# A change to a kernel

A Trainium2 kernel in raw Bass. Each change is traced through the code before it is run; then its result is given, and at the end why.

## The inputs

From the reference program:

~~~python
kernel_name = 'mk_seq_preln_d4_jaxref_r8_19bf1b'
~~~

The reference program's inputs, by name, type and shape:

~~~text
L0_attn_hidden_states: float32 [4, 1024, 128]
L0_attn_Wq: float32 [128, 128]
L0_attn_bq: float32 [128]
L0_attn_Wk: float32 [128, 128]
L0_attn_bk: float32 [128]
L0_attn_Wv: float32 [128, 128]
L0_attn_bv: float32 [128]
L0_attn_Wo: float32 [128, 128]
L0_attn_bo: float32 [128]
L0_ffn_gate_w: float32 [8, 128]
L0_ffn_w_up: float32 [8, 384, 128]
L0_ffn_w_down: float32 [8, 128, 192]
L0_ffn_sg_gate: float32 [192, 128]
L0_ffn_sg_up: float32 [192, 128]
L0_ffn_sg_down: float32 [128, 192]
L1_attn_w_qkv: float32 [384, 128]
L1_attn_w_o: float32 [128, 128]
L1_ffn_router_w: float32 [8, 128]
L1_ffn_W1: float32 [8, 128, 512]
L1_ffn_b1: float32 [8, 512]
L1_ffn_W2: float32 [8, 512, 128]
L1_ffn_b2: float32 [8, 128]
L2_attn_W_in: float32 [128, 512]
L2_attn_conv_w: float32 [256, 4]
L2_attn_conv_b: float32 [256]
L2_attn_W_x: float32 [256, 96]
L2_attn_W_dt: float32 [64, 256]
L2_attn_b_dt: float32 [256]
L2_attn_A_log: float32 [256, 16]
L2_attn_D: float32 [256]
L2_attn_W_out: float32 [256, 128]
L2_ffn_Wg: float32 [16, 128]
L2_ffn_W1: float32 [16, 128, 128]
L2_ffn_W2: float32 [16, 64, 128]
L2_ffn_Ws1: float32 [128, 256]
L2_ffn_Ws2: float32 [128, 128]
L3_attn_Win: float32 [128, 768]
L3_attn_conv_w: float32 [256, 4]
L3_attn_conv_b: float32 [256]
L3_attn_Wx: float32 [256, 192]
L3_attn_Wdt: float32 [64, 256]
L3_attn_bdt: float32 [256]
L3_attn_A_log: float32 [256, 128]
L3_attn_D: float32 [256]
L3_attn_ln_g: float32 [256]
L3_attn_ln_b: float32 [256]
L3_attn_Wout: float32 [256, 128]
L3_attn_res_scale: float32 [1]
L3_ffn_W_fc: float32 [512, 128]
L3_ffn_W_proj: float32 [128, 512]
~~~

## The kernel

This version passes the check below. Parts that the changes do not touch are left out, as marked.

~~~python
from contextlib import ExitStack
import numpy as np
import concourse.bass as bass
from concourse import mybir
from concourse.alu_op_type import AluOpType as ALU
ACT = mybir.ActivationFunctionType
F32 = mybir.dt.float32
BF16 = mybir.dt.bfloat16
AX = mybir.AxisListType
P = 128
BATCH, SEQ = 4, 1024
TOK = BATCH * SEQ
CH = 512
NCH = TOK // CH
# ... lines 15 to 25 left out
class Stage:
    def __init__(self, nc, name):
        self.nc, self.name, self.ctx, self.sems = nc, name, ExitStack(), []
# ... lines 29 to 31 left out
        for sem in self.sems:
            self.nc.sync.sem_clear(sem)
        self.ctx.close()
    def sb(self, name, shape, dt=F32):
        return self.ctx.enter_context(self.nc.sbuf_tensor(f"{self.name}_{name}", shape, dt))
    def ps(self, name, shape, dt=F32):
        return self.ctx.enter_context(self.nc.psum_tensor(f"{self.name}_{name}", shape, dt))
    def sem(self, name):
        self.sems.append(self.ctx.enter_context(self.nc.semaphore(f"{self.name}_{name}")))
        return self.sems[-1]
class Weights:
    def __init__(self, nc, g, name, items, at=0):
        self.here = g.ctx.enter_context(nc.semaphore(f"{name}_here"))
        self.tiles, self.moves = {}, []
        for key, shape, source in items:
            size = int(np.prod(shape[1:]))
            flat = g.area[0:shape[0], at:at + size]
            names = "abc"[:len(shape) - 1]
            sizes = dict(zip(names[1:], shape[2:]))
            self.tiles[key] = flat if len(shape) == 2 else flat.rearrange(f"p ({' '.join(names)}) -> p {' '.join(names)}", **sizes)
            self.moves.append((self.tiles[key], source))
            at += size
        self.end, self.all = at, 16 * len(items)
    def load(self, sp):
        for tile, source in self.moves:
            sp.dma_start(tile, source, allow_slow_non_contiguous=True).then_inc(self.here, 16)
def chunk(c):
# ... lines 59 to 66 stand in the diff
            self.sq, small = room
        else:
# ... lines 69 to 111 stand in the diff
    def scalar(self, act):
        def square(c):
# ... lines 114 to 120 stand in the diff
            act.activation(self.log[m][rows, :], self.var_ps[m][rows, :], ACT.Ln, bias=self.g.eps[rows, :]).then_inc(self.log_done, 1)
            act.wait_ge(self.log_done, m + 1)
            act.activation(self.inv[m][rows, :], self.log[m][rows, :], ACT.Exp, scale=-0.5).then_inc(self.inv_done, 1)
# ... lines 124 to 141 stand in the diff
    with Stage(nc, "load") as s:
        xin, over = s.sb("xin", [P, NT, P]), s.sb("over", [P, P])
        ps = s.ps("ps", [P, NCH, CH])
# ... lines 145 to 151 stand in the diff
            @block.sync
            def _(sp):
                sp.dma_start(g.ident[:, :], ident).then_inc(const_in, 16)
                for i in range(4):
# ... lines 156 to 159 left out
            def _(pool):
                pool.memset(g.eps[:, :], EPS).then_inc(ready, 1)
                pool.memset(g.ones[:, :], 1.0).then_inc(ready, 1)
                pool.memset(g.mean[:, :], 1.0 / P).then_inc(ready, 1)
                pool.memset(over[:, :], 1.0 / P).then_inc(ready, 1)
                pool.wait_ge(ready, 4)
                pool.wait_ge(const_in, 16)
                pool.tensor_tensor(g.centre[:, :], g.ident[:, :], over[:, :], ALU.subtract).then_inc(ready, 1)
                pool.tensor_copy(g.ident_b[:, :], g.ident[:, :]).then_inc(ready, 1)
                pool.wait_ge(ready, 6)
            @block.tensor
            def _(pe):
                pe.wait_ge(const_in, 16)
                pe.wait_ge(ready, 6)
                for t in range(NT):
                    if t % q == 0:
                        pe.wait_ge(x_in[t // q], 16)
                    mm = pe.transpose(ps[:, t // 4, (t % 4) * P:(t % 4 + 1) * P], xin[:, t, :], g.ident[:, :])
# ... lines 178 to 185 left out
            def _(act):
                act.wait_ge(ready, 6)
                norm.scalar(act)
            @block.vector
            def _(dve):
                for c in range(NCH):
                    dve.wait_ge(turned, c + 1)
                    dve.tensor_copy(g.xT[:, c * CH:(c + 1) * CH], ps[:, c, :]).then_inc(copied, 1)
                dve.wait_ge(copied, NCH)
                norm.vector(dve)
def pair_norm_stage(nc, g, name, tiles, gain):
    src = dst = tiles
    k = len(tiles)
    with Stage(nc, name) as s:
# ... lines 200 to 202 left out
        ps = s.ps("ps", [P, 8, CH])
        bank = lambda i: ps[:, i, :]
        mean_ps, var_ps = [bank(i) for i in range(3)], [bank(3), bank(4)]
        spread = [[bank(i) for i in (5, 6, 7, 0)], [bank(i) for i in (1, 2, 3, 4)]]
        w_ready, mean_ready, centred, squared = (s.sem(x) for x in ("w_ready", "mean_ready", "centred", "squared"))
        var_ready, log_done, inv_done, inv_spread, scaled, table = (
            s.sem(x) for x in ("var_ready", "log_done", "inv_done", "inv_spread", "scaled", "table"))
        cols = lambda c: slice(c * CH, (c + 1) * CH)
        group = lambda q: slice(32 * q, 32 * q + 32)
        with nc.Block() as block:
# ... lines 213 to 216 left out
            def _(pe):
                def mean(c):
                    if c >= 3:
                        pe.wait_ge(centred, k * (c - 2))
# ... lines 221 to 223 left out
                def variance(m):
                    pe.wait_ge(squared, 4 * k * (m + 1))
                    for i in range(k):
                        for q in range(4):
                            mm = pe.matmul(var_ps[m][group(q), :], mean_w[:, 0:32], sq[:, i, cols(4 * m + q)],
                                           start=i == 0, stop=i == k - 1)
                    mm.then_inc(var_ready, 1)
                def broadcast(m):
                    pe.wait_ge(inv_done, m + 1)
                    if m == 0:
                        pe.wait_ge(centred, k * 7)
                    else:
                        pe.wait_ge(centred, k * NCH)
                    for q in range(4):
                        mm = pe.matmul(spread[m][q], g.ident[group(q), 32 * q:32 * q + 1].to_broadcast([32, P]),
                                       inv[group(q), m, :], start=True, stop=True)
                    mm.then_inc(inv_spread, 1)
# ... lines 241 to 250 left out
            def _(dve):
                def scale(m):
                    dve.wait_ge(inv_spread, m + 1)
                    for q in range(4):
                        for i in range(k):
                            x = dst[i][:, cols(4 * m + q)]
                            dve.scalar_tensor_tensor(out=x, in0=x, scalar=gain.tiles["lg"][:, i:i + 1],
                                                     in1=spread[m][q], op0=ALU.mult, op1=ALU.mult).then_inc(scaled, 1)
                for c in range(NCH):
                    dve.wait_ge(mean_ready, c + 1)
                    for i in range(k):
                        dve.tensor_tensor(dst[i][:, cols(c)], src[i][:, cols(c)], mean_ps[c % 3], ALU.subtract).then_inc(centred, 1)
                dve.wait_ge(centred, k * NCH)
# ... lines 264 to 266 left out
                dve.wait_ge(scaled, k * NCH)
            @block.scalar
            def _(act):
                def square(c):
                    for i in range(k):
                        act.wait_ge(centred, k * c + i + 1)
                        act.activation(sq[:, i, cols(c)], dst[i][:, cols(c)], ACT.Square).then_inc(squared, 1)
                def inverse_root(m):
                    act.wait_ge(var_ready, m + 1)
                    act.activation(log[:, m, :], var_ps[m], ACT.Ln, bias=g.eps[:, :]).then_inc(log_done, 1)
                    act.wait_ge(log_done, m + 1)
                    act.activation(inv[:, m, :], log[:, m, :], ACT.Exp, scale=-0.5).then_inc(inv_done, 1)
# ... lines 279 to 286 left out
def store_stage(nc, g, out):
    with Stage(nc, "store") as s:
        y = s.sb("y", [P, NT, P])
        ps = s.ps("ps", [P, NCH, CH])
        turned, copied, stored = s.sem("turned"), s.sem("copied"), s.sem("stored")
# ... lines 292 to 318 left out
def qkv_stage(nc, g, name, w, vsb, stacks, tiles, stored, first_here, rope, ahead):
    qst, kst = tiles
    ITEMS = 2 * NCH
    with Stage(nc, name) as s:
# ... lines 323 to 327 left out
        ps, v_ps = s.ps("ps", [P, 6, CH]), s.ps("v", [P, 2, CH])
# ... lines 329 to 331 left out
        cols = lambda c: slice(c * CH, (c + 1) * CH)
        per = 2 if rope else 1
        bank = lambda k, r: ps[:, 2 * (k % 3) + r, :] if rope else ps[:, k % 6, :]
        hi, mid, lo = (lambda k, i=i: part[:, k % 4, i[k % 2], :] for i in (HI, MID, LO))
        with nc.Block() as block:
# ... lines 337 to 380 left out
            def _(pe):
# ... lines 382 to 390 left out
                for k in range(ITEMS):
# ... lines 392 to 395 left out
                    for r, n in enumerate((("wq", "wqr"), ("wk", "wkr"))[k % 2][:per]):
                        pe.matmul(bank(k, r), wt[n][:, :], g.xn[:, cols(k // 2)], start=True, stop=True).then_inc(prod, 1)
# ... lines 398 to 440 left out
            def _(act):
                def high(k):
# ... lines 443 to 448 left out
                    act.copy(hi(k), full[:, k % 4, :] if rope else bank(k, 0)).then_inc(hi_done, 1)
                def middle(k):
                    act.wait_ge(rest_done, k + 1)
                    act.copy(mid(k), rest[:, k % 4, :]).then_inc(mid_done, 1)
# ... lines 453 to 459 left out
def attention_stage(nc, g, name, vsb, stacks, tiles, stored, first_here, w, den, rden, scale, factor, after, blank):
    with Stage(nc, name) as s:
# ... lines 462 to 472 left out
        st = s.ps("st", [P, 3, CH])
        s1 = s.ps("s1", [P, 2, 2, CH])
        av = s.ps("av", [P, CH])
# ... lines 476 to 486 left out
        s1_moved, pool_step, moved_used = s.sem("s1_moved"), s.sem("pool_step"), s.sem("moved_used")
        LEVELS = 4
        moved = g.area[:, 4608:4608 + 2 * CH].rearrange("p (h t) -> p h t", t=CH)
# ... lines 490 to 496 stand in the diff
        own = lambda cut: cut - (cut > OFF)
        EARLY, LATE = (BATCH - 1) * PAIRS * 4, (NPAIR - 1) * 4
        by_chunk = rden.rearrange("(b h f) t -> b f h t", b=BATCH, f=2)
        cols = lambda c: slice(c * CH, (c + 1) * CH)
        with nc.Block() as block:
# ... lines 502 to 569 left out
            def _(sp):
# ... lines 571 to 579 left out
                def result(b, hp):
                    sp.wait_ge(evac, PAIRS * b + hp + 1)
                    for gr in range(4):
                        r = (2 * hp + gr // 2) * HD
                        sp.dma_start(g.xn[r:r + HD, chunk(2 * b + gr % 2)],
# ... lines 585 to 764 left out
            def _(dve):
# ... lines 766 to 812 left out
                def scale_ctx(c):
                    dve.wait_ge(inv_here[c], 16 if c < NCH - 2 else 48)
                    dve.tensor_tensor(g.xn[:, cols(c)], g.xn[:, cols(c)], rb[:, c, :], ALU.mult).then_inc(ctx_ready, 1)
                def add(c):
                    x, projected = g.xT[:, cols(c)], s1[:, c % 4 // 2, c % 2, :]
                    dve.wait_ge(proj_ready, c + 1)
                    if bo is None:
                        dve.scalar_tensor_tensor(out=x, in0=projected, scalar=factor, in1=x,
                                                 op0=ALU.mult, op1=ALU.add).then_inc(added, 1)
                    else:
                        dve.scalar_tensor_tensor(out=x, in0=projected, scalar=bo[:, :], in1=x,
                                                 op0=ALU.add, op1=ALU.add).then_inc(added, 1)
# ... lines 825 to 843 left out
                dve.wait_ge(added, NCH)
                norm.vector(dve)
def attention(nc, g, name, qkv, out, rope, scale, factor, ahead, after, blank=None):
# ... lines 847 to 849 left out
    stored = [g.ctx.enter_context(nc.semaphore(f"{name}_stored{u}")) for u in range(4)]
    first_here = g.ctx.enter_context(nc.semaphore(f"{name}_first_here"))
    with ExitStack() as kept:
        vsb = kept.enter_context(nc.sbuf_tensor(f"{name}_v", [P, NT, P], F32))
        tiles = [[kept.enter_context(nc.sbuf_tensor(f"{name}_{x}st{u}", [P, SEQ], BF16)) for u in range(4)] for x in "qk"]
# ... lines 855 to 866 left out
class Logits:
    def __init__(self, s, gate, e, banks=None):
        self.gate, self.e = gate, e
        self.gate32, self.rows = s.sb("gate32", [P, 32]), s.sb("gate_rows", [P, 2, CH])
        self.row_ps, self.tok_ps = banks or (s.ps("gate_row", [P, 2, CH]), s.ps("gate_tok", [P, 2, CH]))
        self.padded, self.rows_ready, self.rows_copied, self.logits = (
            s.sem(x) for x in ("padded", "rows_ready", "rows_copied", "logits"))
# ... lines 874 to 877 left out
    def multiply(self, pe, g, between=lambda: None):
        pe.wait_ge(self.padded, 2)
        for m in range(2):
            for q in range(4):
                c = 4 * m + q
                mm = pe.matmul(self.row_ps[32 * q:32 * q + 32, m, :], self.gate32[:, :], g.xn[:, c * CH:(c + 1) * CH],
# ... lines 884 to 891 left out
    def copy_rows(self, act):
        for m in range(2):
            act.wait_ge(self.rows_ready, m + 1)
            act.copy(self.rows[:, m, :], self.row_ps[:, m, :]).then_inc(self.rows_copied, 1)
# ... lines 896 to 903 left out
def mixture_stage(nc, g, name, route, w):
    E = 16
    wide, units = [P, NT, E], 8 * NCH
    with Stage(nc, name) as s:
# ... lines 908 to 912 left out
        held_g, held_u = s.sb("held_g", [P, NCH, CH]), s.sb("held_u", [P, NCH, CH])
        sg, h1, h = s.sb("sg", [P, 2, CH]), s.sb("h1", [P, 5, CH]), s.sb("h", [P, 4, CH])
        share, shared = s.sb("share", [P, 6, CH]), s.sb("shared", [P, 2, CH])
        ps = s.ps("ps", [P, 8, CH])
        gp, up, tps, yp = ps[:, 0:2, :], ps[:, 2:4, :], ps[:, 4:6, :], ps[:, 6:8, :]
# ... lines 918 to 921 left out
        comb_ready, turn_done, turn_copied = s.sem("comb_ready"), s.sem("turn_done"), [s.sem(f"turn_copied{i}") for i in range(2)]
        sent, share_in = [s.sem(f"sent{i}") for i in range(2)], [s.sem(f"share_in{u}") for u in range(6)]
        held_ready, held_done, shared_done = s.sem("held_ready"), s.sem("held_done"), s.sem("shared_done")
# ... lines 925 to 931 stand in the diff
                             turned[32 * j:32 * j + E, half, :].rearrange("r (c p) -> r c p", p=P)).then_inc(sent[half], 16)
        with nc.Block() as block:
            @block.sync
# ... lines 935 to 956 left out
            def _(pe):
                def hold(c):
                    if c >= 2:
                        pe.wait_ge(held_done, 2 * (c - 1))
                    pe.matmul(gp[:, c % 2, :], wg[:, 8, :], g.xn[:, cols(c)], start=True, stop=True)
                    pe.matmul(up[:, c % 2, :], wu[:, 8, :], g.xn[:, cols(c)], start=True, stop=True).then_inc(held_ready, 1)
                def widen(j):
# ... lines 964 to 968 left out
                    pe.matmul(gp[:, j % 2, :], wg[:, t, :], g.xn[:, cols(c)], start=True, stop=True).then_inc(g_ready, 1)
                    if j >= 2:
                        pe.wait_ge(h1_done, j - 1)
                    pe.matmul(up[:, j % 2, :], wu[:, t, :], g.xn[:, cols(c)], start=True, stop=True).then_inc(u_ready, 1)
# ... lines 973 to 1005 left out
            def _(dve):
# ... lines 1007 to 1011 left out
                def first(j):
                    c = j // 8
                    if j % 8 == 0:
# ... lines 1015 to 1017 left out
                        dve.tensor_tensor(shared[:, c % 2, :], held_g[:, c, :], held_u[:, c, :], ALU.mult).then_inc(shared_done, 1)
# ... lines 1019 to 1059 left out
            def _(act):
                def hold(c):
                    act.wait_ge(held_ready, c + 1)
                    act.activation(held_g[:, c, :], gp[:, c % 2, :], ACT.Silu).then_inc(held_done, 1)
                    act.copy(held_u[:, c, :], up[:, c % 2, :]).then_inc(held_done, 1)
# ... lines 1065 to 1091 left out
class Blank:
    PER = 3
    def __init__(self, nc, ctx, zero):
        self.zero = zero
        self.zeroed, self.cleared = (ctx.enter_context(nc.semaphore("f0_" + n)) for n in ("zeroed", "cleared"))
        self.sent = nc.dram_tensor("f0_sent", [PICK_SLOTS, PICK_WIDE], F32, kind="Internal").ap()
        self.by_row = self.sent.rearrange("(i p) d -> p i d", p=P)
        self.all = 16 * (PICK_SLOTS // P // self.PER)
# ... lines 1100 to 1105 left out
class Picked:
    def __init__(self, nc, ctx, blank):
        make = lambda n, shape, dt=F32: ctx.enter_context(nc.sbuf_tensor("f0_" + n, shape, dt))
        self.rows = make("rows", [P, 2 * NT * PICK_WIDE])
        self.slot = make("slot", [P, 2 * NT], mybir.dt.int32)
        self.ends, self.block_k = make("ends", [P, 8]), make("block_k", [P, PICK_BLOCKS])
        self.sent, self.blank = blank.sent, blank
        self.back = nc.dram_tensor("f0_back", [2 * TOK + PICK_SLOTS, P], F32, kind="Internal").ap()
def pick_stage(nc, g, name, w, picked):
    e, most = 8, TOK // PICK_BLOCK
    wide, both = [P, NT, e], [P, 2 * NT, e]
    n_rows = PICK_SLOTS // P
    with Stage(nc, name) as s:
# ... lines 1119 to 1131 left out
        step, turned, copied = (s.sem(x) for x in ("step", "turned", "copied"))
# ... lines 1133 to 1135 left out
        with nc.Block() as block:
# ... lines 1137 to 1149 left out
            def _(pe):
# ... lines 1151 to 1153 left out
                for t in range(NT):
                    if t % 4 == 0 and t >= 8:
                        pe.wait_ge(copied, 2 * (t // 4 - 1))
# ... lines 1157 to 1214 left out
            def _(act):
                found.copy_rows(act)
                def take(c):
                    act.wait_ge(turned, c + 1)
                    for r in range(2):
                        act.copy(rows[:, r, 4 * c:4 * c + 4, 0:P],
                                 tps[:, c % 2, :].rearrange("p (t d) -> p t d", d=P)).then_inc(copied, 1)
# ... lines 1222 to 1242 left out
def pick_glu_stage(nc, g, name, w, picked, ahead):
# ... lines 1244 to 1246 left out
    with Stage(nc, name) as s:
# ... lines 1248 to 1257 left out
        xp, za, zb = s.ps("xp", [P, 2, CH]), s.ps("za", [P, 2, CH]), s.ps("zb", [P, 2, CH])
        rp = s.ps("rp", [P, 2, CH])
        kept = lambda x: g.ctx.enter_context(nc.semaphore(f"{name}_{x}"))
        scattered, r_sent = kept("scattered"), [kept(f"r_sent{u}") for u in range(3)]
        s_ready, s_silu, s_h, s_y, s_added = (s.sem(x) for x in ("s_ready", "s_silu", "s_h", "s_y", "s_added"))
        step, known, w_copied = s.sem("step"), s.sem("known"), s.sem("w_copied")
        x_here, tails_taken = [s.sem(f"x_here{i}") for i in range(4)], s.sem("tails_taken")
# ... lines 1265 to 1271 stand in the diff
        with nc.Block() as block:
            @block.gpsimd
            def _(pool):
                rows = picked.rows[:, :].rearrange("p (t d) -> p t d", d=PICK_WIDE)
# ... lines 1276 to 1301 left out
            def _(pe):
                def shared_up(c):
                    for t in range(2):
                        if c >= 1:
                            pe.wait_ge(s_h, 2 * (c - 1) + t + 1)
                        pe.matmul(za[:, t, :], shared[:, t, :], g.xn[:, cols(c)], start=True, stop=True)
                        pe.matmul(zb[:, t, :], shared[:, 2 + t, :], g.xn[:, cols(c)], start=True, stop=True).then_inc(s_ready, 1)
                def shared_down(c):
                    if c >= 2:
                        pe.wait_ge(s_added, c - 1)
                    for t in range(2):
                        pe.wait_ge(s_h, 2 * c + t + 1)
                        mm = pe.matmul(xp[:, c % 2, :], shared[:, 4 + t, :], h1[:, t, :], start=t == 0, stop=t == 1)
                    mm.then_inc(s_y, 1)
                def turn_x(i):
# ... lines 1317 to 1320 left out
                    for j in range(wide):
                        mm = pe.transpose(xp[:, i % 2, j * P:(j + 1) * P], xs[:, (i // 3) % 4, wide * (i % 3) + j, 0:P],
                                          g.ident[:, :])
                    mm.then_inc(x_turned, 1)
                def up(i):
# ... lines 1326 to 1330 left out
                    pe.matmul(za[:, i % 2, 0:PICK_BLOCK], wb[:, i % ring, 0:P], x, start=True, stop=True)
                    pe.matmul(za[:, i % 2, PICK_BLOCK:CH], wb[:, i % ring, 2 * P:3 * P], x, start=True, stop=True).then_inc(z_ready, 1)
                    pe.matmul(zb[:, i % 2, 0:PICK_BLOCK], wb[:, i % ring, P:2 * P], x, start=True, stop=True).then_inc(z_ready, 1)
                def down(i):
# ... lines 1335 to 1337 left out
                    for j in range(wide):
                        rows = rp[:, i % 2, j * P:(j + 1) * P]
# ... lines 1340 to 1358 left out
                banks = [za[:, 0, :], za[:, 1, :], zb[:, 0, :], zb[:, 1, :]]
                for c in range(NCH):
                    if c % 2 == 0:
                        pe.wait_ge(got_here[c // 2], 32)
                    if c >= 4:
                        pe.wait_ge(o_added, c - 3)
# ... lines 1365 to 1375 left out
            def _(act):
                for c in range(NCH):
                    for t in range(2):
# ... lines 1379 to 1381 left out
                        act.activation(sg1[:, t, :], za[:, t, :], ACT.Silu).then_inc(s_silu, 1)
                def take_weights(i):
# ... lines 1384 to 1386 left out
                    act.copy(wb[:, i % ring, :], own[:, bass.ds(first, per_expert)]).then_inc(w_copied, 1)
# ... lines 1388 to 1391 left out
                for i in range(PICK_BLOCKS):
# ... lines 1393 to 1395 left out
                    act.activation(sg1[:, i % 2, 0:PICK_BLOCK], za[:, i % 2, 0:PICK_BLOCK], ACT.Silu).then_inc(silu_done, 1)
                    act.activation(sg3[:, i % 2, :], za[0:64, i % 2, PICK_BLOCK:CH], ACT.Silu).then_inc(silu_done, 1)
# ... lines 1398 to 1401 left out
            def _(dve):
# ... lines 1403 to 1412 left out
                def shared_add(c):
                    dve.wait_ge(s_y, c + 1)
                    dve.tensor_tensor(g.xT[:, cols(c)], g.xT[:, cols(c)], xp[:, c % 2, :], ALU.add).then_inc(s_added, 1)
# ... lines 1416 to 1463 left out
                banks = [za[:, 0, :], za[:, 1, :], zb[:, 0, :], zb[:, 1, :]]
# ... lines 1465 to 1470 left out
BLOCK = 256
# ... lines 1472 to 1474 left out
class Routed:
    def __init__(self, nc, ctx):
        make = lambda n, shape, dt=F32: ctx.enter_context(nc.sbuf_tensor("f1_" + n, shape, dt))
        self.rows, self.slot = make("rows", [P, NT, WIDE]), make("slot", [P, NT], mybir.dt.int32)
        self.expert = make("expert", [P, BLOCKS], mybir.dt.int32)
        self.ends, self.block_k = make("ends", [P, 8]), make("block_k", [P, BLOCKS])
        self.b1, self.b2 = make("b1c", [P, BLOCKS, 4]), make("b2c", [P, BLOCKS])
        self.sent = nc.dram_tensor("f1_sent", [SLOTS, WIDE], F32, kind="Internal").ap()
        self.back = nc.dram_tensor("f1_back", [TOK + SLOTS, P], F32, kind="Internal").ap()
def top1_stage(nc, g, name, w, routed):
    e, bits = 8, 14
    wide = [P, NT, e]
    with Stage(nc, name) as s:
# ... lines 1488 to 1506 left out
        step, turned, copied = (s.sem(x) for x in ("step", "turned", "copied"))
# ... lines 1508 to 1513 left out
        with nc.Block() as block:
# ... lines 1515 to 1653 left out
            def _(act):
# ... lines 1655 to 1657 left out
                for c in range(NCH):
                    act.wait_ge(turned, c + 1)
                    act.copy(routed.rows[:, 4 * c:4 * c + 4, 0:P],
                             tps[:, c % 2, :].rearrange("p (t d) -> p t d", d=P)).then_inc(copied, 1)
def expert_stage(nc, g, name, w, routed, ahead):
    per, wide = 4, BLOCK // P
    groups = [range(i, min(i + 3, BLOCKS)) for i in range(0, BLOCKS, 3)]
    with Stage(nc, name) as s:
# ... lines 1666 to 1675 left out
        xp, yr_ps = s.ps("xp", [P, 2, CH]), s.ps("yr_ps", [P, 2, CH])
        yp, rp = yr_ps[:, 0, 0:BLOCK], yr_ps[:, 1, 0:BLOCK]
        zp = s.ps("zp", [P, 4, CH])
        kept = lambda x: g.ctx.enter_context(nc.semaphore(f"{name}_{x}"))
        scattered, x_here = kept("scattered"), [s.sem(f"x_here{i}") for i in range(len(groups))]
        x_turned, x_copied = s.sem("x_turned"), s.sem("x_copied")
        z_ready, relu_done, y_ready, y_copied = (s.sem(x) for x in ("z_ready", "relu_done", "y_ready", "y_copied"))
        r_turned, r_copied = s.sem("r_turned"), s.sem("r_copied")
# ... lines 1684 to 1690 stand in the diff
        back = routed.back[0:TOK, :].rearrange("(t p) d -> p t d", p=P)
        at = lambda i: (slice((i % 2) * BLOCK, (i % 2 + 1) * BLOCK))
        with nc.Block() as block:
            @block.gpsimd
# ... lines 1695 to 1730 left out
            def _(pe):
                def turn_x(i):
# ... lines 1733 to 1736 left out
                    for j in range(wide):
                        mm = pe.transpose(xp[:, i % 2, j * P:(j + 1) * P], xs[:, wide * i + j, 0:P], g.ident[:, :])
                    mm.then_inc(x_turned, 1)
                def up(i):
# ... lines 1741 to 1744 left out
                    for t in range(per):
                        pe.matmul(zp[:, 2 * (i % 2) + t // 2, at(t)], wu[:, i % 4, t * P:(t + 1) * P], xt[:, i % 2, :],
# ... lines 1747 to 1756 left out
                def turn_y(i):
# ... lines 1758 to 1760 left out
                    for j in range(wide):
                        mm = pe.transpose(rp[:, j * P:(j + 1) * P], y[:, i % 2, j * P:(j + 1) * P], g.ident[:, :])
# ... lines 1763 to 1773 left out
                for c in range(NCH):
                    pe.wait_ge(got_here[c], 16)
                    if c >= 4:
                        pe.wait_ge(o_added, c - 3)
                    for j in range(4):
                        mm = pe.transpose(zp[:, c % 4, j * P:(j + 1) * P], got[:, 4 * c + j, :], g.ident[:, :])
# ... lines 1780 to 1786 left out
            def _(act):
                def rows(i):
# ... lines 1789 to 1791 left out
                    act.copy(yr[:, i % 3, :, :], rp.rearrange("p (j d) -> p j d", d=P)).then_inc(r_copied, 1)
# ... lines 1793 to 1806 left out
            def _(dve):
# ... lines 1808 to 1829 left out
                def take_x(i):
# ... lines 1831 to 1833 left out
                    dve.tensor_copy(xt[:, i % 2, :], xp[:, i % 2, 0:BLOCK]).then_inc(x_copied, 1)
# ... lines 1835 to 1868 left out
        cols = lambda c: slice(c * CH, (c + 1) * CH)
# ... lines 1870 to 1950 left out
def mamba_dt_stage(nc, g, name, w, xs, dt, bcs, ahead):
    with Stage(nc, name) as s:
# ... lines 1953 to 1958 left out
        xp, vp = s.ps("xp", [96, 2, CH]), s.ps("vp", [P, 3, 2, CH])
# ... lines 1960 to 1965 left out
        cols = lambda c: slice(c * CH, (c + 1) * CH)
        sums_on_pool = lambda c: c % 2 == 0
        with nc.Block() as block:
# ... lines 1969 to 2003 left out
            def _(act):
                def take(c):
                    act.wait_ge(x_ready, c + 1)
                    act.copy(dtl[0:64, cols(c)], xp[0:64, c % 2, :]).then_inc(low_copied, 1)
                    act.copy(bcs[0:32, cols(c)], xp[64:96, c % 2, :]).then_inc(hi_done, 1)
# ... lines 2009 to 2036 left out
            def _(dve):
                for c in range(NCH):
                    dve.wait_ge(hi_done, c + 1)
                    st = lambda i: dve.wait_ge(bc_step, 4 * c + i)
                    if c >= 1:
                        st(0)
                    dve.tensor_tensor(rest[:, :], xp[64:96, c % 2, :], bcs[0:32, cols(c)], ALU.subtract).then_inc(bc_step, 1)
                    st(1)
                    dve.tensor_copy(mid[:, :], rest[:, :]).then_inc(bc_step, 1)
                    st(2)
# ... lines 2047 to 2065 left out
def mamba_scan_stage(nc, g, name, w, xs, dt, bcs, z_dram, ahead):
    with Stage(nc, name) as s:
# ... lines 2068 to 2074 left out
        hc = g.xn[:, :].rearrange("p (k t) -> p k t", t=SEQ)
        dtx, zb = s.sb("dtx", [P, 2, SEQ]), s.sb("zb", [P, 2, SEQ])
        bps, cps, yps = s.ps("bps", [P, 2, 2, CH]), s.ps("cps", [P, 2, CH]), s.ps("yps", [P, 2, CH])
        (sel_ready, a_exp, a_ready, b_ready, c_ready, c_copied, da_done, dtx_done, dbx_done, scan_done,
         hc_done, acc_done, y_used, gated, o_ready, added) = (s.sem(x) for x in (
             "sel_ready", "a_exp", "a_ready", "b_ready", "c_ready", "c_copied", "da_done", "dtx_done",
             "dbx_done", "scan_done", "hc_done", "acc_done", "y_used", "gated", "o_ready", "added"))
        z_in = [s.sem(f"z_in{u}") for u in range(2)]
        zs = z_dram.rearrange("(x p) t -> p x t", p=P)
        both = lambda ps: ps.rearrange("p f t -> p (f t)")
# ... lines 2085 to 2092 stand in the diff
                for weights in ahead:
                    weights.load(sp)
                for q in range(SEGS):
                    if q >= 2:
                        sp.wait_ge(gated, q - 1)
                    sp.dma_start(zb[:, q % 2, :], zs[:, q % 2, span(q)]).then_inc(z_in[q % 2], 16)
            @block.tensor
            def _(pe):
                def accumulate(k):
# ... lines 2102 to 2105 left out
                    for f in range(2):
                        mm = pe.matmul(yps[:, f, :], g.ident[:, :], hc[:, k % 4, f * CH:(f + 1) * CH],
                                       start=n == 0, stop=n == NS - 1)
                    mm.then_inc(acc_done, 1)
                def project(c):
                    pe.wait_ge(gated, 2 * (c // 2) + 2)
                    if c >= 6:
                        pe.wait_ge(added, c - 5)
# ... lines 2114 to 2119 left out
                for k in range(STEPS):
# ... lines 2121 to 2123 left out
                    for f in range(2):
                        mm = pe.matmul(bps[:, k % 2, f, :], sel[:, n:n + 1].to_broadcast([96, P]),
# ... lines 2126 to 2129 left out
                    for f in range(2):
                        mm = pe.matmul(cps[:, f, :], sel[:, NS + n:NS + n + 1].to_broadcast([96, P]),
# ... lines 2132 to 2152 left out
            def _(act):
# ... lines 2154 to 2158 left out
                for k in range(STEPS):
# ... lines 2160 to 2167 left out
                    act.copy(cb[:, k % 2, :], both(cps[:, :, :])).then_inc(c_copied, 1)
                norm.scalar(act)
            @block.vector
            def _(dve):
                def finish(q):
                    x = xs[:, q % 2, span(q)]
                    dve.wait_ge(acc_done, NS * (q + 1))
                    dve.scalar_tensor_tensor(out=x, in0=x, scalar=dcol[:, q % 2:q % 2 + 1], in1=both(yps[:, :, :]),
                                             op0=ALU.mult, op1=ALU.add).then_inc(y_used, 1)
                def add(c):
                    x = g.xT[:, c * CH:(c + 1) * CH]
                    dve.wait_ge(o_ready, c + 1)
                    dve.tensor_tensor(x, x, out_bank(c), ALU.add).then_inc(added, 1)
# ... lines 2181 to 2200 left out
                dve.wait_ge(added, NCH)
                norm.vector(dve)
            @block.gpsimd
            def _(pool):
                def gate(q):
# ... lines 2206 to 2208 left out
                    pool.tensor_tensor(y, y, zb[:, q % 2, :], ALU.mult).then_inc(gated, 1)
# ... lines 2210 to 2229 left out
def ssm_stage(nc, g, name, w, xs, gate):
    with Stage(nc, name) as s:
# ... lines 2232 to 2248 left out
        cols = lambda c: slice(c * CH, (c + 1) * CH)
        both = lambda t: t.rearrange("p f t -> p (f t)")
# ... lines 2251 to 2253 left out
        with nc.Block() as block:
# ... lines 2255 to 2335 left out
            def _(act):
                def c_copy(c):
                    act.wait_ge(c_ready, c + 1)
                    act.copy(cc[:, cols(c)], x3[:, c % 2, :]).then_inc(c_copied, 1)
# ... lines 2340 to 2345 left out
                act.copy(wxt[:, :, :].rearrange("p i d -> p (i d)"), x3[0:64, 0, 0:2 * P]).then_inc(wt_copied, 1)
                for m in range(2):
                    act.wait_ge(rows_ready, m + 1)
                    act.copy(rows[:, m, :], x0[:, m, :]).then_inc(rows_copied, 1)
# ... lines 2350 to 2431 left out
def ssm_out_stage(nc, g, name, w, yn, gate):
    with Stage(nc, name) as s:
        wout, lb, rs = (w.tiles[x] for x in ("wout", "lb", "rs"))
        yg = s.sb("yg", [P, 4, 2, CH])
# ... lines 2436 to 2442 stand in the diff
            def _(dve):
                def weigh(c):
                    if c >= 4:
# ... lines 2446 to 2449 left out
                def add(c):
                    dve.wait_ge(o_ready, c + 1)
                    x = g.xT[:, cols(c)]
                    dve.scalar_tensor_tensor(out=x, in0=ps[:, c % 4, :], scalar=rs[:, :], in1=x, op0=ALU.mult,
                                             op1=ALU.add).then_inc(added, 1)
# ... lines 2455 to 2461 left out
                dve.wait_ge(added, NCH)
# ... lines 2463 to 2467 left out
            def _(pe):
                pe.wait_ge(w.here, w.all)
                for c in range(NCH):
                    if c >= 4:
                        pe.wait_ge(added, c - 3)
                    for i in range(2):
                        pe.wait_ge(gated, 2 * c + i + 1)
                        mm = pe.matmul(ps[:, c % 4, :], wout[:, i, :], yg[:, c % 4, i, :], start=i == 0, stop=i == 1)
# ... lines 2476 to 2481 left out
def spike_stage(nc, g, name, w):
# ... lines 2483 to 2486 left out
    with Stage(nc, name) as s:
# ... lines 2488 to 2491 left out
        zp, yp, cp = s.ps("zp", [P, 3, CH]), s.ps("yp", [P, 2, CH]), s.ps("cp", [P, 2, CH])
        z_ready, relu_done, h_done = (s.sem(x) for x in ("z_ready", "relu_done", "h_done"))
        y_ready, y_copied, stepped, added = (s.sem(x) for x in ("y_ready", "y_copied", "stepped", "added"))
# ... lines 2495 to 2497 left out
        with nc.Block() as block:
            @block.tensor
            def _(pe):
# ... lines 2501 to 2508 left out
                def count(c):
                    pe.wait_ge(spiked, c + 1)
                    if c >= 2:
                        pe.wait_ge(added, c - 1)
# ... lines 2513 to 2517 left out
                for j, (c, t) in enumerate(units):
                    if j >= 3:
                        pe.wait_ge(relu_done, j - 2)
                    pe.matmul(zp[:, j % 3, 0:wide[c]], wfc[:, t, :], g.xn[:, spans[c]], start=True, stop=True).then_inc(z_ready, 1)
# ... lines 2522 to 2529 left out
            def _(act):
                for j, (c, t) in enumerate(units):
                    act.wait_ge(z_ready, j + 1)
                    act.activation(r[:, j % 2, 0:wide[c]], zp[:, j % 3, 0:wide[c]], ACT.Relu).then_inc(relu_done, 1)
                    act.wait_ge(relu_done, j + 1)
                    act.activation(h[:, j % 3, 0:wide[c]], r[:, j % 2, 0:wide[c]], ACT.Square).then_inc(h_done, 1)
                    if t == tiles - 1:
# ... lines 2537 to 2539 left out
                        act.copy(y[:, c % 3, 0:wide[c]], yp[:, c % 2, 0:wide[c]]).then_inc(y_copied, 1)
            @block.vector
            def _(dve):
                def add(c):
                    x = g.xT[:, spans[c]]
                    dve.wait_ge(counted, c + 1)
                    dve.scalar_tensor_tensor(out=x, in0=cp[:, c % 2, 0:wide[c]], scalar=1.0 / steps, in1=x, op0=ALU.mult,
                                             op1=ALU.add).then_inc(added, 1)
# ... lines 2548 to 2572 left out
                dve.wait_ge(added, n_spans)
def build(nc, a, out):
    with ExitStack() as ctx:
# ... lines 2576 to 2578 left out
        g.xT, g.xn = buffer("xT", [P, TOK]), buffer("xn", [P, TOK])
# ... lines 2580 to 2602 left out
            gate0.tiles["before"] = g.area[:, gate0.end:gate0.end + P]
            gate0.moves.append((gate0.tiles["before"], a["f1_before"]))
# ... lines 2605 to 2643 left out
        with nc.sbuf_tensor("m3_xs", [P, 2, TOK], F32) as xs, nc.sbuf_tensor("m3_gate", [P, 2, TOK], F32) as gate:
# ... lines 2645 to 2745 left out
~~~

## The check

Each version is built for the chip and then run in the instruction-level simulator with its race detector on. The run must end, and the outputs must be finite and agree with the reference within bounds. A version can fail by a data race, a semaphore race, a deadlock, NaN or inf, wrong values, a read of memory that it has not written, or a refusal by the build. The simulator fills memory that was never written with NaN and refuses most reads of bytes that still belong to an earlier tile.

## Change 1, to the kernel above

~~~diff
--- before.py
+++ after.py
@@ -59,8 +59,8 @@
     return bass.ds(c * CH, CH)
 class Norm:
     GROUPS = (range(0, 3), range(3, 6), range(6, NCH))
-    def __init__(self, s, g, banks, ready, room=None):
-        self.g, self.ready = g, ready
+    def __init__(self, s, g, banks, ready, room=None, by_dve=()):
+        self.g, self.ready, self.by_dve = g, ready, [*by_dve, 6, 7]
         if room is None:
             room = s.sb("norm", [P, TOK + 6 * CH])
         if isinstance(room, list):
@@ -69,43 +69,49 @@
             self.sq, small = room[:, 0:TOK], room[:, TOK:TOK + 6 * CH]
         self.log = [small[:, m * CH:(m + 1) * CH] for m in range(3)]
         self.inv = [small[:, (3 + m) * CH:(4 + m) * CH] for m in range(3)]
-        self.centre_ps, self.var_ps = banks[0:3], [banks[3], banks[4], banks[0]]
-        self.spread_ps = [[banks[i] for i in group] for group in ((5, 6, 7), (2, 3, 4), (1, 5))]
-        self.centred, self.squared, self.copied, self.var_ready, self.log_done, self.inv_done, self.inv_spread, self.scaled = (
-            s.sem("norm_" + x) for x in ("centred", "squared", "copied", "var_ready", "log_done", "inv_done", "inv_spread", "scaled"))
+        self.centre_ps, self.var_ps = banks[0:3], [banks[3], banks[4], banks[3]]
+        self.spread_ps = [banks[5:8], banks[5:8], [banks[4], banks[2]]]
+        self.centred, self.squared, self.act_copied, self.dve_copied, self.var_ready, self.log_done, self.inv_done, self.inv_spread, self.scaled = (
+            s.sem("norm_" + x) for x in ("centred", "squared", "act_copied", "dve_copied", "var_ready", "log_done", "inv_done",
+                                         "inv_spread", "scaled"))
     def cols(self, c):
         return slice(c * CH, (c + 1) * CH)
+    def wait_copied(self, engine, c):
+        if c in self.by_dve:
+            engine.wait_ge(self.dve_copied, sum(i in self.by_dve for i in range(c + 1)))
+        else:
+            engine.wait_ge(self.act_copied, sum(i not in self.by_dve for i in range(c + 1)))
     def centre(self, pe, c):
         pe.wait_ge(self.ready, c + 1)
         if c >= 3:
-            pe.wait_ge(self.copied, c - 2)
+            self.wait_copied(pe, c - 3)
         pe.matmul(self.centre_ps[c % 3], self.g.centre[:, :], self.g.xT[:, self.cols(c)], start=True, stop=True).then_inc(self.centred, 1)
         if c == 3:
             self.variance(pe, 0)
         if c == 6:
-            self.variance(pe, 1)
+            self.spread(pe, 0)
     def variance(self, pe, m):
         chunks = self.GROUPS[m]
         pe.wait_ge(self.squared, chunks[-1] + 1)
         if m == 2:
-            pe.wait_ge(self.copied, 7)
+            pe.wait_ge(self.log_done, 1)
         for q, c in enumerate(chunks):
             mm = pe.matmul(self.var_ps[m][32 * q:32 * q + 32, :], self.g.mean[:, :], self.sq[:, self.cols(c)], start=True, stop=True)
         mm.then_inc(self.var_ready, 1)
     def spread(self, pe, m):
         pe.wait_ge(self.inv_done, m + 1)
         if m == 1:
-            pe.wait_ge(self.copied, 6)
+            pe.wait_ge(self.scaled, 3)
         if m == 2:
-            pe.wait_ge(self.copied, NCH)
-            pe.wait_ge(self.scaled, 1)
+            pe.wait_ge(self.log_done, 2)
+            self.wait_copied(pe, 5)
         for q in range(len(self.GROUPS[m])):
             group = slice(32 * q, 32 * q + 32)
             mm = pe.matmul(self.spread_ps[m][q], self.g.ident[group, 32 * q:32 * q + 1].to_broadcast([32, P]),
                            self.inv[m][group, :], start=True, stop=True)
         mm.then_inc(self.inv_spread, 1)
     def finish(self, pe):
-        self.spread(pe, 0)
+        self.variance(pe, 1)
         self.variance(pe, 2)
         self.spread(pe, 1)
         self.spread(pe, 2)
@@ -114,7 +120,7 @@
             act.wait_ge(self.centred, c + 1)
             act.activation(self.sq[:, self.cols(c)], self.centre_ps[c % 3], ACT.Square).then_inc(self.squared, 1)
         def copy(c):
-            act.copy(self.g.xn[:, self.cols(c)], self.centre_ps[c % 3]).then_inc(self.copied, 1)
+            act.copy(self.g.xn[:, self.cols(c)], self.centre_ps[c % 3]).then_inc(self.act_copied, 1)
         def inverse_root(m):
             rows = slice(0, 32 * len(self.GROUPS[m]))
             act.wait_ge(self.var_ready, m + 1)
@@ -124,18 +130,26 @@
         act.preload_act_table_set("natural_log_exp_and_others")
         for c in range(NCH):
             square(c)
-            copy(c)
+            if c not in self.by_dve:
+                copy(c)
             if c == 3:
                 inverse_root(0)
-            if c == 6:
-                inverse_root(1)
+        inverse_root(1)
         inverse_root(2)
     def vector(self, dve):
+        def copy(c):
+            dve.wait_ge(self.squared, c + 1)
+            dve.tensor_copy(self.g.xn[:, self.cols(c)], self.centre_ps[c % 3]).then_inc(self.dve_copied, 1)
+        for c in self.by_dve[:-2]:
+            copy(c)
         for m, chunks in enumerate(self.GROUPS):
-            dve.wait_ge(self.copied, chunks[-1] + 1)
+            if m == 1:
+                copy(6)
+                copy(7)
             dve.wait_ge(self.inv_spread, m + 1)
             for q, c in enumerate(chunks):
                 x = self.g.xn[:, self.cols(c)]
+                self.wait_copied(dve, c)
                 dve.tensor_tensor(x, x, self.spread_ps[m][q], ALU.mult).then_inc(self.scaled, 1)
         dve.wait_ge(self.scaled, NCH)
 def load_stage(nc, g, x, ident, ahead):
@@ -145,7 +159,7 @@
         const_in, x_in = s.sem("const_in"), [s.sem(f"x_in{i}") for i in range(4)]
         turned, copied = s.sem("turned"), s.sem("copied")
         ready = s.sem("ready")
-        norm = Norm(s, g, [ps[:, c, :] for c in range(NCH)], copied)
+        norm = Norm(s, g, [ps[:, c, :] for c in (0, 1, 2, 3, 7, 4, 5, 6)], copied)
         src = x.rearrange("b (t p) d -> p (b t) d", p=P)
         q = NT // 4
         with nc.Block() as block:
@@ -490,7 +504,7 @@
         den_in, inverted, inv_out = s.sem("den_in"), s.sem("inverted"), s.sem("inv_out")
         inv_here = [s.sem(f"inv_here{c}") for c in range(NCH)]
         ctx_ready, proj_ready, added = s.sem("ctx_ready"), s.sem("proj_ready"), s.sem("added")
-        norm = Norm(s, g, [st[:, i, :] for i in range(3)] + [av[:, :]] + [s1[:, i // 2, i % 2, :] for i in range(4)], added,
+        norm = Norm(s, g, [st[:, i, :] for i in range(3)] + [av[:, :]] + [s1[:, i // 2, i % 2, :] for i in (3, 0, 1, 2)], added,
                     pt[:, :, :].rearrange("p k t -> p (k t)"))
         UNITS, CUTS, LEAD, OFF = 32, 16, 10, 3
         OWN = CUTS - 1
@@ -925,7 +939,8 @@
         g_ready, u_ready, silu_done = s.sem("g_ready"), s.sem("u_ready"), s.sem("silu_done")
         h1_done, h_done, y_ready, y_added = (s.sem(x) for x in ("h1_done", "h_done", "y_ready", "y_added"))
         norm = Norm(s, g, [ps[:, i, :] for i in range(8)], y_added, [held_g[:, :, :].rearrange("p c t -> p (c t)"),
-                                                                    held_u[:, 0:6, :].rearrange("p c t -> p (c t)")])
+                                                                    held_u[:, 0:6, :].rearrange("p c t -> p (c t)")],
+                    range(6))
         cols = lambda c: slice(c * CH, (c + 1) * CH)
         def send(engine, half, j):
             engine.dma_start(by_group[j, :, 4 * half:4 * half + 4, :],
@@ -1265,7 +1280,7 @@
         x_turned, x_copied, z_ready, silu_done = (s.sem(x) for x in ("x_turned", "x_copied", "z_ready", "silu_done"))
         h_done, y_ready, r_copied, padded = s.sem("h_done"), s.sem("y_ready"), s.sem("r_copied"), s.sem("padded")
         got_here, o_turned, o_added = [s.sem(f"got_here{c}") for c in range(NCH // 2)], s.sem("o_turned"), s.sem("o_added")
-        norm = Norm(s, g, [xp[:, 0, :], xp[:, 1, :], rp[:, 0, :], rp[:, 1, :], za[:, 0, :], za[:, 1, :], zb[:, 0, :], zb[:, 1, :]], o_added)
+        norm = Norm(s, g, [xp[:, 0, :], xp[:, 1, :], rp[:, 0, :], rp[:, 1, :], zb[:, 1, :], za[:, 0, :], za[:, 1, :], zb[:, 0, :]], o_added)
         sent = picked.sent.rearrange("(i p) d -> p i d", p=P)
         back = picked.back[0:2 * TOK, :].rearrange("(r t p) d -> p r t d", r=2, p=P)
         cols = lambda c: slice(c * CH, (c + 1) * CH)
@@ -1684,7 +1699,7 @@
         to_ready, r_sent = s.sem("to_ready"), [kept(f"r_sent{u}") for u in range(3)]
         got_here = [s.sem(f"got_here{c}") for c in range(NCH)]
         o_turned, o_added = s.sem("o_turned"), s.sem("o_added")
-        norm = Norm(s, g, [xp[:, 0, :], xp[:, 1, :], yr_ps[:, 0, :], yr_ps[:, 1, :]] + [zp[:, i, :] for i in range(4)], o_added,
+        norm = Norm(s, g, [xp[:, 0, :], xp[:, 1, :], yr_ps[:, 0, :], yr_ps[:, 1, :]] + [zp[:, i, :] for i in (3, 0, 1, 2)], o_added,
                     [routed.rows[:, :, :].rearrange("p t d -> p (t d)")[:, 0:TOK],
                      xs[:, :, :].rearrange("p i d -> p (i d)")[:, 0:6 * CH]])
         sent = routed.sent.rearrange("(i p) d -> p i d", p=P)
@@ -2085,8 +2100,8 @@
         span = lambda q: slice(q // 2 * SEQ, (q // 2 + 1) * SEQ)
         out_bank = lambda c: cps[:, c % 2, :] if c < 2 or c >= 6 else bps[:, (c - 2) // 2, c % 2, :]
         room = [da[:, :, :].rearrange("p k t -> p (k t)"), hs[:, :, :].rearrange("p k t -> p (k t)")]
-        norm = Norm(s, g, [yps[:, 0, :], yps[:, 1, :], bps[:, 0, 0, :], bps[:, 0, 1, :], bps[:, 1, 0, :], bps[:, 1, 1, :],
-                           cps[:, 0, :], cps[:, 1, :]], added, room)
+        norm = Norm(s, g, [yps[:, 0, :], yps[:, 1, :], bps[:, 0, 0, :], bps[:, 0, 1, :], cps[:, 1, :], bps[:, 1, 0, :],
+                           bps[:, 1, 1, :], cps[:, 0, :]], added, room, range(2, 6))
         with nc.Block() as block:
             @block.sync
             def _(sp):
@@ -2436,7 +2451,7 @@
         ps = s.ps("ps", [P, 4, CH])
         gated, o_ready, added = (s.sem(x) for x in ("gated", "o_ready", "added"))
         norm_ps = s.ps("norm_ps", [P, 4, CH])
-        norm = Norm(s, g, [norm_ps[:, i, :] for i in range(4)] + [ps[:, i, :] for i in range(4)], added)
+        norm = Norm(s, g, [norm_ps[:, i, :] for i in range(4)] + [ps[:, i, :] for i in (3, 0, 1, 2)], added)
         cols = lambda c: slice(c * CH, (c + 1) * CH)
         with nc.Block() as block:
             @block.vector
~~~

### Trace

1. Hunks in order.
 - `Norm.__init__`: gains `by_dve`, stored as `[*by_dve, 6, 7]`.
 - Bank tables: `var_ps` becomes b3, b4, b3. `spread_ps` becomes b5-b7, b5-b7, (b4, b2). `copied` splits into `act_copied` and `dve_copied`.
 - PE methods: new `wait_copied`; `spread(0)` now follows centre 6; `variance(1)` moves to `finish`; waits change.
 - `scalar`: ACT copies only chunks outside `by_dve`; `inverse_root(1)` moves after the loop.
 - `vector`: DVE copies its own chunks into `g.xn`, with waits per chunk.
 - Seven call sites: load, attention, pick-glu, expert, mamba and ssm_out permute banks; mixture keeps its order. Mixture passes `range(6)`, mamba `range(2, 6)`.

2. Counts of `wait_copied`. Default `by_dve` is [6, 7]: chunk 0 gives act_copied 1, chunk 5 gives 6; chunk 6 gives dve_copied 1, chunk 7 gives 2. Mixture has [0..7], so chunk c gives dve_copied c+1. Mamba has [2..7]: chunks 0 and 1 give act_copied 1 and 2; chunk 2 gives dve_copied 1, chunk 5 gives 4, chunk 7 gives 6. The DVE issues `by_dve[:-2]` ascending, then 6 and 7, so each count names the intended copy. Each semaphore has one incrementing engine, which leaves no alternative increment to satisfy a wait.

3. Centre banks: is a bank overwritten while still read? Chunks 0..7 sit in b0,b1,b2,b0,b1,b2,b0,b1. Centre 3 waits for copy 0, centre 5 for copy 2, centre 7 for copy 4. An ACT copy follows its square on ACT, whose queue the Trainium skill calls strict FIFO. A DVE copy first does `dve.wait_ge(self.squared, c + 1)`, so dve_copied carries the square's completion. That same wait keeps ACT and DVE from reading one bank together, which the skill lists as a collision even for two reads.

4. Variance banks. `variance(0)` writes b3 rows 0-95. `variance(2)` writes b3 rows 0-63 and first waits `log_done` 1, the completion of the Ln reading the earlier contents. `variance(1)` owns b4. The old m == 2 wait on copied 7 protected b0; b0 is no longer the target, so removing it exposes nothing.

5. Spread banks. `spread(0)` uses b5-b7 and `spread(1)` reuses them after `scaled` 3, which counts all three group-0 multiplies. `spread(2)` writes b4 after `log_done` 2 (Ln of group 1) and b2 after `self.wait_copied(pe, 5)`; chunk 5 is the last in b2. The removed waits on copied 6 and 8 belonged to banks b2, b0 and b1 under the old tables.

6. Deadlock with default arguments. PE: centres 0-3, variance 0 (squared 3), centres 4-6, spread 0 (inv_done 1), centre 7, then variance 1 (squared 6), variance 2 (squared 8), spread 1, spread 2. ACT reaches inverse_root 0 after square and copy 3; it needs var_ready 1, issued right after centre 3. ACT then does squares 4-7 and copies 4-5. Centre 7 needs copy 4, which needs only centre 4. DVE: group 0 scaled after inv_spread 1, copies 6 and 7 after squared 7 and 8, then group 1. Spread 1 needs scaled 3, given before those copies. ACT's inverse_root 1 and 2 meet var_ready 2 and 3 from `finish`. No cycle.

7. Mixture: DVE copies 0-5 before any scaling. Copy 5 needs square 5, which follows inverse_root 0, which needs variance 0 after centre 3, which needs DVE copy 0. Copy 0 needs only square 0. Centre 7 needs copy 4. This closes provided no stage work on PE that DVE awaits lies after centre 3. The PE call sites are left out, but b0 is `gp[:, 0, :]`, which units through j = 62 use. Centre 0 waits only for y_added 1, so a correct starting version has its centres after the unit work; DVE is then not waiting on later PE work.

8. DVE same-engine hazard: `x` is written by DVE `tensor_copy` and read by DVE `tensor_tensor`. The skill warns that such a read needs a semaphore despite the drain. `self.wait_copied(dve, c)` stands directly before each multiply, and for chunks 6 and 7 it waits dve_copied. ACT-written chunks get the act_copied wait there as well.

9. The earlier `spread(0)`: centre 6 establishes only ready ≥ 7. Could b5-b7 still hold chunk 7's stage result? Load: b5-b7 are banks 4,5,6 and b4 is bank 7. Attention: projected index is c % 4, so chunk 7 is s1 index 3 = b4 and chunks 4-6 are b5-b7. Pick-glu: zb1 holds chunk 7 and is b4. Expert: zp[3] is b4. ssm_out: ps[3] is b4. Mamba: out_bank(4), (5), (6) are bps10, bps11, cps0 = b5-b7; out_bank(7) is cps1 = b4. b4 is first written by variance 1, after centre 7, hence ready 8.

10. Mixture did not permute: b6 and b7 are the two `yp` banks, and chunk 7's y is presumably in b7. Does ready ≥ 7 leave its add unordered with spread 0? Centre 6 also waits dve_copied 4, from copies DVE issues in `norm.vector`. As in the other stages that call stands behind the adds on DVE (mixture's own call is not printed), and strict FIFO puts the add's read before those copies. That orders b7.

11. Mamba: centre 5 is the first to wait on a DVE copy (copy 2), so all projects must precede it on PE; those lines are left out. `project` waits `added` only for c >= 6, on adds 1 and 2, which DVE issues independently of the norm. b2 is bps00 = out_bank(2), and centre 2 waits added 3. `g.xn` is aliased as `hc`; the copy to it follows centred and squared, after PE's accumulates, the same causal chain as the ACT copy.

12. Other xn readers: in attention, projection c reads xn before added c, then centre c, square c and the copy follow. Moving copies 6 and 7 to DVE makes them later still. An fp32 `tensor_copy` from PSUM to SBUF is a legal DVE operation. One semaphore is added per norm; a total cannot be formed, and the growth is one. No SBUF growth.

13. Weighing: no fault follows from the printed lines. The riskiest access is spread 0's write of b5-b7 before chunk 7 is known added. The bank permutations close it in six stages, and the `dve_copied` wait in `centre` closes it in mixture. The residual doubt is the unprinted PE order in mixture and mamba. The forecast is a pass.

Verdict before the run: it passes the check (chance of passing: 86 in 100).

### Result

The version passed the check. It also gave the right result on a Trainium2 chip.

## Why change 1 passed

A near version failed with a data race:

~~~text
PsumBankConflict: PSUM bank conflict (core 0): DVE READ(load_ps) and the earlier Activation READ(load_ps) both use PSUM bank 0, partitions 0-31, and nothing orders them: the earlier instruction is Activation instruction #15 and engine DVE is only synchronized with Activation instructions through #10.
Prior Instruction I-194 : ACT Activation wait:S[load_norm_centred]>=7 out=[dt.float32@load_norm_set+3072:[[7168, 128], [1, 512]]] in=[dt.float32@load_ps_set:[[4096, 128], [1, 512]], 0, 1, 0] func=ActivationFunctionType.Square  update:S[load_norm_squared]++1
[cut]
~~~

From that version to this one:

~~~diff
--- before.py
+++ after.py
@@ -139,5 +139,5 @@
     def vector(self, dve):
         def copy(c):
-            dve.wait_ge(self.centred, c + 1)
+            dve.wait_ge(self.squared, c + 1)
             dve.tensor_copy(self.g.xn[:, self.cols(c)], self.centre_ps[c % 3]).then_inc(self.dve_copied, 1)
         for c in self.by_dve[:-2]:
~~~

The easiest place to break is the moved copy: ACT squares chunk c out of `centre_ps[c % 3]` and DVE then copies the same bank. The line that holds is `dve.wait_ge(self.squared, c + 1)`: that count is raised by the Square itself, so DVE reads only after ACT's read has completed.

The near version waited on `self.centred` there, which shows only that the PE wrote the bank. Its message prints the ACT side: Square, `load_norm_centred`>=7, so c = 6, output at 3072 = 6 × 512, input bank 0 = 6 % 3. The DVE side is printed only as a READ and is likely `copy(6)`. Counting squares, copies, Ln and Exp in the load stage from 1, Exp of group 0 is #10 and Square of chunk 6 is #15. DVE reached #10 through `inv_spread`, and nothing carried it to #15.

The deciding rule, from the message and the Trainium skill's PSUM page, is that two engines may not use one bank and quadrant together unordered, two reads included. In the kernel before, ACT made both reads in its own queue.

The new bank tables also hold: `spread(0)` runs at `ready` 7, and where the table was permuted chunk 7's bank is `banks[4]`, first written after centre 7.

The trace in hindsight. The forecast was right. Step 3 decided it: it quoted the `squared` wait and named two reads of one bank as the hazard, which is what the near run reported.

Step 5 is false in "belonged to banks b2, b0 and b1": the old group (1, 5) wrote b1 and b5, so the removed waits guarded b2 and b1. Step 6 is false in "which needs only centre 4": with default arguments copy 4 also stands behind `inverse_root(0)` on ACT, needing `var_ready` 1. Neither changes the finding.

Steps 7, 10 and 11 rested on left-out PE and DVE order in mixture and mamba. The pass settles that this build neither deadlocked nor raced there.

To carry over. When one of two reads of one PSUM bank and quadrant moves from ACT to another engine, check that the two reads are ordered with each other (here the moved read waits for the completion of the read left behind), not only after the matmul that filled the bank.
